# Cross-attention: where the row-maximum matmuls sit in the tensor engine's block schedule, and the slots they are spread over

A Trainium2 kernel in raw Bass, reviewed for correctness before it was run.

## The reference

~~~python
import numpy as np
import jax
import jax.numpy as jnp
def _softmax(x, axis=-1):
    return jax.nn.softmax(x, axis=axis)
def _gelu(x):
    return jax.nn.gelu(x, approximate=True)
def _silu(x):
    return jax.nn.silu(x)
def _sigmoid(x):
    return jax.nn.sigmoid(x)
def _layernorm(x, axis=-1, eps=1e-05):
    m = jnp.mean(x, axis=axis, keepdims=True)
    v = jnp.var(x, axis=axis, keepdims=True)
    return (x - m) / jnp.sqrt(v + eps)
def _scatter_add(tgt, idx, src, axis=0):
    return tgt.at[idx].add(src)
def _segment_sum(src, seg, n):
    return jax.ops.segment_sum(src, seg, n)
kernel_name = 'mk_decoder_postln_d1_seqx_r4_a0d5a2'
def setup_inputs(seed: int=0):
    np.random.seed(seed)
    _w = jnp.asarray
    def _rec_inputs():
        import jax
        import jax.numpy as jnp
        _rk = jax.random.key(seed)
        x = 7.22e-05 + 1 * jax.random.normal(jax.random.fold_in(_rk, 1), (4, 512, 512), jnp.float32)
        _lenS = 512 - jax.random.randint(jax.random.fold_in(_rk, 7), (4,), 0, max(1, 512 // 4) + 1, jnp.int32)
        _lenS2 = 1024 - jax.random.randint(jax.random.fold_in(_rk, 8), (4,), 0, max(1, 1024 // 4) + 1, jnp.int32)
        _ctx_2048P = jax.random.normal(jax.random.fold_in(_rk, 11), (4, 16, 512), jnp.float32)
        _ctx_2048c = jax.random.dirichlet(jax.random.fold_in(_rk, 511), 0.3 * jnp.ones((16,), jnp.float32), (4, 1024))
        _ctx_2048t = jnp.einsum('bsk,bkd->bsd', _ctx_2048c, _ctx_2048P)
        _ctx_2048t = _ctx_2048t * jax.lax.rsqrt(jnp.mean(jnp.square(_ctx_2048t)) + 1e-12) * 0.953939
        ctx_2048 = 4.13588e-05 + 0.999923 * (_ctx_2048t + 0.3 * jax.random.normal(jax.random.fold_in(_rk, 611), (4, 1024, 512), jnp.float32))
        _validS = jnp.arange(512)[None, :] < _lenS[:, None]
        _validS2 = jnp.arange(1024)[None, :] < _lenS2[:, None]
        _causal = jnp.tril(jnp.ones((512, 512), dtype=bool))
        mask_BxS2_bf1 = jnp.ones((4, 1024), dtype=bool)
        return (x, ctx_2048, mask_BxS2_bf1)
    x, ctx_2048, mask_BxS2_bf1 = _rec_inputs()
    def _L0_attn_setup():
        import jax, jax.numpy as jnp
        import numpy as np
        H = 16
        key = jax.random.key(seed)
        ks = jax.random.split(key, 9)
        L, N, E, I = (512, 2, 512, 512)
        s = 0.02
        return {'query': jax.random.normal(ks[0], (L, N, E), jnp.float32), 'q_proj': jax.random.normal(ks[1], (I, E), jnp.float32) * s, 'q_bias': jax.random.normal(ks[2], (I,), jnp.float32) * s, 'k_proj': jax.random.normal(ks[3], (I, E), jnp.float32) * s, 'k_bias': jax.random.normal(ks[4], (I,), jnp.float32) * s, 'v_proj': jax.random.normal(ks[5], (I, E), jnp.float32) * s, 'v_bias': jax.random.normal(ks[6], (I,), jnp.float32) * s, 'out_proj': jax.random.normal(ks[7], (E, I), jnp.float32) * s, 'out_bias': jax.random.normal(ks[8], (E,), jnp.float32) * s}
    _L0_attn_all = _L0_attn_setup()
    _L0_attn_in = {k: v for k, v in _L0_attn_all.items() if k in ('q_proj', 'q_bias', 'k_proj', 'k_bias', 'v_proj', 'v_bias', 'out_proj', 'out_bias')}
    del _L0_attn_all
    def _L0_xattn_setup():
        import jax, jax.numpy as jnp
        import numpy as np
        import math
        D_MODEL = 512
        N_Q_HEADS = 16
        N_KV_HEADS = 4
        HEAD_DIM = D_MODEL // N_Q_HEADS
        B = 4
        S = 256
        def _alibi_slopes(num_heads):
            n = 2 ** int(math.floor(math.log2(num_heads)))
            m0 = 2.0 ** (-8.0 / n)
            return m0 ** jnp.arange(1, n + 1, dtype=jnp.float32)
        key = jax.random.key(seed)
        ks = jax.random.split(key, 8)
        xavier = lambda k, fi, fo: jax.random.normal(k, (fi, fo), jnp.float32) * math.sqrt(2.0 / (fi + fo))
        return {'query': jax.random.normal(ks[0], (B, S, D_MODEL), jnp.float32), 'key': jax.random.normal(ks[1], (B, S, D_MODEL), jnp.float32), 'value': jax.random.normal(ks[2], (B, S, D_MODEL), jnp.float32), 'mask': jnp.ones((B, S), dtype=bool), 'Wq': xavier(ks[3], D_MODEL, N_Q_HEADS * HEAD_DIM), 'Wk': xavier(ks[4], D_MODEL, N_KV_HEADS * HEAD_DIM), 'Wv': xavier(ks[5], D_MODEL, N_KV_HEADS * HEAD_DIM), 'Wo': xavier(ks[6], D_MODEL, D_MODEL)}
    _L0_xattn_all = _L0_xattn_setup()
    _L0_xattn_in = {k: v for k, v in _L0_xattn_all.items() if k in ('Wq', 'Wk', 'Wv', 'Wo')}
    del _L0_xattn_all
    def _L0_ffn_setup():
        import jax, jax.numpy as jnp
        import numpy as np
        ACT_BITS = 8
        EPS = 1e-05
        def act_quant(x, bits=ACT_BITS):
            qb = float(2 ** (bits - 1))
            scale = qb / jnp.clip(jnp.max(jnp.abs(x), axis=-1, keepdims=True), EPS)
            xq = jnp.clip(jnp.round(x * scale), -qb, qb - 1) / scale
            return x + jax.lax.stop_gradient(xq - x)
        def weight_quant(w):
            scale = 1.0 / jnp.clip(jnp.mean(jnp.abs(w)), EPS)
            wq = jnp.clip(jnp.round(w * scale), -1.0, 1.0) / scale
            return w + jax.lax.stop_gradient(wq - w)
        def fwht(x):
            shape = x.shape
            n = shape[-1]
            x = x.reshape(-1, n)
            h = 1
            while h < n:
                x = x.reshape(-1, n // (2 * h), 2, h)
                a, b = (x[..., 0, :], x[..., 1, :])
                x = jnp.stack([a + b, a - b], axis=-2).reshape(-1, n)
                h *= 2
            return (x * (1.0 / np.sqrt(n)).astype(np.float32)).reshape(shape)
        def bitlinear(x, w):
            return jnp.einsum('bsh,oh->bso', act_quant(x), weight_quant(w))
        def h_bitlinear(x, w):
            return jnp.einsum('bsh,oh->bso', act_quant(fwht(x)), weight_quant(w))
        key = jax.random.key(seed)
        k1, k2, k3, k4 = jax.random.split(key, 4)
        H, I = (512, 2048)
        B, S = (4, 512)
        std_in = 1.0 / np.sqrt(H)
        std_mid = 1.0 / np.sqrt(I)
        return {'x': jax.random.normal(k1, (B, S, H), dtype=jnp.float32), 'w_gate': jax.random.normal(k2, (I, H), dtype=jnp.float32) * std_in, 'w_up': jax.random.normal(k3, (I, H), dtype=jnp.float32) * std_in, 'w_down': jax.random.normal(k4, (H, I), dtype=jnp.float32) * std_mid}
    _L0_ffn_all = _L0_ffn_setup()
    _L0_ffn_in = {k: v for k, v in _L0_ffn_all.items() if k in ('w_gate', 'w_up', 'w_down')}
    del _L0_ffn_all
    return {'x': x, 'ctx_2048': ctx_2048, 'mask_BxS2_bf1': mask_BxS2_bf1, 'L0_attn_q_proj': _L0_attn_in['q_proj'], 'L0_attn_q_bias': _L0_attn_in['q_bias'], 'L0_attn_k_proj': _L0_attn_in['k_proj'], 'L0_attn_k_bias': _L0_attn_in['k_bias'], 'L0_attn_v_proj': _L0_attn_in['v_proj'], 'L0_attn_v_bias': _L0_attn_in['v_bias'], 'L0_attn_out_proj': _L0_attn_in['out_proj'], 'L0_attn_out_bias': _L0_attn_in['out_bias'], 'L0_xattn_Wq': _L0_xattn_in['Wq'], 'L0_xattn_Wk': _L0_xattn_in['Wk'], 'L0_xattn_Wv': _L0_xattn_in['Wv'], 'L0_xattn_Wo': _L0_xattn_in['Wo'], 'L0_ffn_w_gate': _L0_ffn_in['w_gate'], 'L0_ffn_w_up': _L0_ffn_in['w_up'], 'L0_ffn_w_down': _L0_ffn_in['w_down']}
def reference(x, ctx_2048, mask_BxS2_bf1, L0_attn_q_proj, L0_attn_q_bias, L0_attn_k_proj, L0_attn_k_bias, L0_attn_v_proj, L0_attn_v_bias, L0_attn_out_proj, L0_attn_out_bias, L0_xattn_Wq, L0_xattn_Wk, L0_xattn_Wv, L0_xattn_Wo, L0_ffn_w_gate, L0_ffn_w_up, L0_ffn_w_down):
    import jax
    import jax.numpy as jnp
    def _L0_attn_ref(query, q_proj, q_bias, k_proj, k_bias, v_proj, v_bias, out_proj, out_bias):
        import jax, jax.numpy as jnp
        import numpy as np
        H = 16
        L, N, E = query.shape
        h = H
        d = q_proj.shape[0] // h
        scale = d ** (-0.5)
        def split_heads(x):
            return x.reshape(L, N, h, d).transpose(1, 2, 0, 3)
        q = split_heads(query @ q_proj.T + q_bias) * scale
        k = split_heads(query @ k_proj.T + k_bias)
        v = split_heads(query @ v_proj.T + v_bias)
        scores = jnp.einsum('nhld,nhkd->nhlk', q, k)
        causal = jnp.tril(jnp.ones((L, L), dtype=bool))
        scores = jnp.where(causal, scores, jnp.float32(-10000.0))
        attn = jax.nn.softmax(scores, axis=-1)
        ctx = jnp.einsum('nhlk,nhkd->nhld', attn, v)
        ctx = ctx.transpose(2, 0, 1, 3).reshape(L, N, h * d)
        return ctx @ out_proj.T + out_bias
    def _L0_xattn_ref(query, key, value, mask, Wq, Wk, Wv, Wo):
        import jax, jax.numpy as jnp
        import numpy as np
        import math
        D_MODEL = 512
        N_Q_HEADS = 16
        N_KV_HEADS = 4
        HEAD_DIM = D_MODEL // N_Q_HEADS
        B = 4
        S = 256
        def _alibi_slopes(num_heads):
            n = 2 ** int(math.floor(math.log2(num_heads)))
            m0 = 2.0 ** (-8.0 / n)
            return m0 ** jnp.arange(1, n + 1, dtype=jnp.float32)
        b, q_len, d = query.shape
        kv_len = key.shape[1]
        G = N_KV_HEADS
        Hpg = N_Q_HEADS // G
        dh = HEAD_DIM
        Q = (query @ Wq).reshape(b, q_len, G, Hpg, dh)
        K = (key @ Wk).reshape(b, kv_len, G, dh)
        V = (value @ Wv).reshape(b, kv_len, G, dh)
        Q = Q / math.sqrt(dh)
        scores = jnp.einsum('bqghd,bkgd->bghqk', Q, K)
        rel = jnp.arange(kv_len, dtype=jnp.float32)[None, :] - jnp.arange(q_len, dtype=jnp.float32)[:, None]
        m = _alibi_slopes(N_Q_HEADS).reshape(1, G, Hpg, 1, 1)
        scores = scores + m * rel[None, None, None]
        neg = jnp.finfo(scores.dtype).min
        scores = jnp.where(mask[:, None, None, None, :], scores, neg)
        w = jax.nn.softmax(scores, axis=-1)
        out = jnp.einsum('bghqk,bkgd->bqghd', w, V)
        out = out.reshape(b, q_len, G * Hpg * dh)
        return out @ Wo
    def _L0_ffn_ref(x, w_gate, w_up, w_down):
        import jax, jax.numpy as jnp
        import numpy as np
        ACT_BITS = 8
        EPS = 1e-05
        def act_quant(x, bits=ACT_BITS):
            qb = float(2 ** (bits - 1))
            scale = qb / jnp.clip(jnp.max(jnp.abs(x), axis=-1, keepdims=True), EPS)
            xq = jnp.clip(jnp.round(x * scale), -qb, qb - 1) / scale
            return x + jax.lax.stop_gradient(xq - x)
        def weight_quant(w):
            scale = 1.0 / jnp.clip(jnp.mean(jnp.abs(w)), EPS)
            wq = jnp.clip(jnp.round(w * scale), -1.0, 1.0) / scale
            return w + jax.lax.stop_gradient(wq - w)
        def fwht(x):
            shape = x.shape
            n = shape[-1]
            x = x.reshape(-1, n)
            h = 1
            while h < n:
                x = x.reshape(-1, n // (2 * h), 2, h)
                a, b = (x[..., 0, :], x[..., 1, :])
                x = jnp.stack([a + b, a - b], axis=-2).reshape(-1, n)
                h *= 2
            return (x * (1.0 / np.sqrt(n)).astype(np.float32)).reshape(shape)
        def bitlinear(x, w):
            return jnp.einsum('bsh,oh->bso', act_quant(x), weight_quant(w))
        def h_bitlinear(x, w):
            return jnp.einsum('bsh,oh->bso', act_quant(fwht(x)), weight_quant(w))
        gate = bitlinear(x, w_gate)
        up = bitlinear(x, w_up)
        intermediate = jax.nn.silu(gate) * up
        return h_bitlinear(intermediate, w_down)
    x = _layernorm(x + _L0_attn_ref(x, L0_attn_q_proj, L0_attn_q_bias, L0_attn_k_proj, L0_attn_k_bias, L0_attn_v_proj, L0_attn_v_bias, L0_attn_out_proj, L0_attn_out_bias), axis=-1)
    x = _layernorm(x + _L0_xattn_ref(x, ctx_2048, ctx_2048, mask_BxS2_bf1, L0_xattn_Wq, L0_xattn_Wk, L0_xattn_Wv, L0_xattn_Wo), axis=-1)
    x = _layernorm(x + _L0_ffn_ref(x, L0_ffn_w_gate, L0_ffn_w_up, L0_ffn_w_down), axis=-1)
    return x
_drawn_inputs = setup_inputs
def setup_inputs(seed=0):
    import zlib
    import numpy as np
    out = dict(_drawn_inputs(seed))
    spreads = {}
    factors = {'L0_attn_q_proj': 3.892,
     'L0_attn_q_bias': 39.293,
     'L0_attn_k_proj': 3.911,
     'L0_attn_k_bias': 64.0,
     'L0_attn_v_bias': 6.883,
     'L0_attn_out_bias': 3.52}
    for name, (base, spread) in spreads.items():
        noise = np.random.default_rng([zlib.crc32(name.encode()), seed]).standard_normal(out[name].shape)
        drawn = base * np.exp(spread * noise) if base else spread * noise
        out[name] = jnp.asarray(drawn.astype(out[name].dtype))
    for name, factor in factors.items():
        out[name] = (out[name] * factor).astype(out[name].dtype)
    return out
~~~

## The kernel before

This version passed the check below.

Parts that the change does not touch are left out, as marked.

~~~python
import numpy as np
import concourse.bass as bass
from concourse import mybir
from contextlib import ExitStack
F32 = mybir.dt.float32
BF16 = mybir.dt.bfloat16
U8 = mybir.dt.uint8
ACT = mybir.ActivationFunctionType
ALU = mybir.AluOpType
AX = mybir.AxisListType
P = 128
B, S, D = 4, 512, 512
S2 = 1024
H, DH = 16, 32
G = 4
HPG = H // G
I = 2048
KT = D // P
NT = S // P
KVT = S2 // P
MI = I // P
EPS = 1e-5
SCALE = DH ** -0.5
MAGIC = 1.5 * 2.0 ** 23
MASKED = -2.0 ** 100
def self_attention(nc, A, x_sb):
    with ExitStack() as ctx:
        def sb(name, shape, dt=F32):
            return ctx.enter_context(nc.sbuf_tensor("a_" + name, shape, dt))
        def sem(name):
            return ctx.enter_context(nc.semaphore("a_" + name))
# ... lines 32 to 57 left out
        ps_qkv = [ctx.enter_context(nc.psum_tensor(f"a_ps_qkv{n}", [P, D], F32)) for n in range(4)]
        ps_t = ctx.enter_context(nc.psum_tensor("a_ps_t", [P, D], F32))
        ps_o = [ctx.enter_context(nc.psum_tensor(f"a_ps_o{n}", [P, D], F32)) for n in range(2)]
# ... lines 61 to 77 left out
        ROWS = 11
        STEPS_ATT = 4 + 3 * (3 + 9)
        STEPS_LN = B * 4 + 1 + B
        NRING = len(ps_qkv)
# ... lines 82 to 137 left out
        def _(pe):
            def project(i, b, first=False):
                for w in range(3):
                    n = 3 * b + w
                    if not first or n >= NRING:
                        pe.wait_ge(qkv_taken, 3 * B * i + n - NRING + 1)
                    for k in range(KT):
                        last = nc.tensor.matmul(slot(i, n), xT[:, k, b, :], w_qkv[:, k, w * D:(w + 1) * D],
                                                start=k == 0, stop=k == KT - 1)
                    last.then_inc(qkv_done, 1)
            def slot(i, n):
                return ps_qkv[n % 4][:]
            def transpose(i):
# ... lines 151 to 189 left out
        def _(dve):
# ... lines 191 to 196 left out
            def count(ins, other):
                ins.then_inc(other, 1)
            def row(i, b, first=False):
                for w in range(3):
                    n = 3 * b + w
# ... lines 202 to 205 left out
                q, k, v = (qkv[:, w] for w in range(3))
                if not first:
                    dve.wait_ge(t_done, B * i)
                if b == 0:
# ... lines 210 to 232 left out
                dve.wait_ge(ctx_ready, B * i + b + 1)
            def norm(i):
                dve.wait_ge(xn_in, 16 * i + 16)
                for b in range(B):
# ... lines 237 to 239 left out
                    link(nc.vector.tensor_tensor(y[:, b, :], y[:, b, :], b_out[:], ALU.add))
                    link(nc.vector.bn_stats(stats[:, b, :], y[:, b, :]))
                link(nc.vector.tensor_tensor(mean[:], stats[:, :, 1], stats[:, :, 4], ALU.add))
                link(nc.vector.tensor_tensor(dif[:], stats[:, :, 1], stats[:, :, 4], ALU.subtract))
                link(nc.vector.tensor_tensor(sq[:], dif[:], dif[:], ALU.mult))
                link(nc.vector.tensor_tensor(var[:], stats[:, :, 2], stats[:, :, 5], ALU.add))
                nc.vector.scalar_tensor_tensor(out=var[:], in0=sq[:], scalar=D / 4.0, in1=var[:], op0=ALU.mult,
                                               op1=ALU.add).then_inc(var_ready, 1)
                link(nc.vector.tensor_scalar(mean[:], mean[:], 0.5, None, ALU.mult))
                dve.wait_ge(std_done, i + 1)
                link(nc.vector.reciprocal(rstd[:], std[:]))
                for b in range(B):
                    link(nc.vector.tensor_scalar(
                        x_sb[:, bass.ds(B * i + b, 1), :].rearrange("p o c -> p (o c)"), y[:, b, :],
                        mean[:, b:b + 1], rstd[:, b:b + 1], ALU.subtract, ALU.mult))
            dve.wait_ge(consts_in, 48)
            for b in range(B):
                row(0, b, True)
            start[0] += done[0]
            done[0] = 0
            def tile(i):
                row(i, 0)
                row(i, 1)
                norm(i - 1)
                row(i, 2)
                row(i, 3)
            tile(1)
            per = done[0]
            start0 = start[0] + per
            with dve.Fori(2, NT) as i:
                start[0] = start0 + (i - 2) * per
                done[0] = 0
                tile(i)
            start[0] = start0 + (NT - 2) * per
            done[0] = 0
            norm(NT - 1)
MASK_ROW = 9
def cross_schedule(turn):
    slots = {n: [] for n in range(BLOCKS + 1)}
    if turn != "first":
        slots[1].append(("den", G - 1, "before"))
        for t in range(NT):
            slots[4 + t].append(("out", t, "before"))
        slots[STD_SLOT + 2].append(("norm", 0, "before"))
    for m in range(MX):
        slots[5 + m * 23 // MX].append(("mx", 1, m))
        if turn != "last":
            slots[BLOCKS // 2 + 4 + m * 23 // MX].append(("mx", 0, m))
    slots[29].append(("ext", 1, 0))
    for u in range(G - 1):
        slots[(u + 1) * BPU + 1].append(("den", u, "now"))
    if turn != "last":
        for kind, n, at in (("T", 0, 11), ("T", 1, 12), ("T", 2, 13), ("T", 3, 14), ("Q", 0, 15), ("Q", 1, 16), ("Q", 2, 18),
                            ("Q", 3, 19), ("K", 0, 21), ("K", 1, 23), ("V", 0, 25), ("V", 1, 27)):
            slots[at].append((kind, n, 0))
        slots[60].append(("ext", 0, 0))
    else:
        slots[BLOCKS].append(("den", G - 1, "end"))
        slots[BLOCKS] += [("out", t, "end") for t in range(NT)] + [("norm", 0, "end")]
    return slots
def job_numbers(slots):
    names = [j for n in sorted(slots) for j in slots[n] if j[0] not in ("mx", "norm")]
    return {j: n for n, j in enumerate(names)}
HALF_HEADS = H // 2
BPU = 2 * KVT
BLOCKS = G * BPU
MX = HALF_HEADS * NT * 2
STD_SLOT = 8
RING = 4
FIRST = [("T", t, 0) for t in range(NT)] + [("Q", g, 0) for g in range(G)] + [("K", c, 0) for c in range(2)] \
    + [("V", c, 0) for c in range(2)]
def cross_attention(nc, A, x_sb):
    with ExitStack() as ctx:
        def sb(name, shape, dt=F32):
            return ctx.enter_context(nc.sbuf_tensor("c_" + name, shape, dt))
        def sem(name):
            return ctx.enter_context(nc.semaphore("c_" + name))
        wq = sb("wq", [P, KT, D])
        wk = sb("wk", [P, KT, P])
        wv = sb("wv", [P, KT, P])
        wo = sb("wo", [P, KT, D])
        ident = sb("ident", [P, P])
        ident_b = sb("ident_b", [P, P], BF16)
        ones = sb("ones", [P, DH])
        eps = sb("eps", [P, 1])
        mask = sb("mask", [B, S2], U8)
        mask_b = sb("mask_b", [B, S2], BF16)
        mask_rows = nc.dram_tensor("mask_rows", [B, S2], BF16, kind="Internal").ap()
        ctxT = sb("ctxT", [P, KT, S2])
        xcur = sb("xcur", [P, NT, D])
        xT = sb("xT", [P, KT, S])
        y = xT
        full = sb("full", [P, 2, S])
        q_hi = sb("q_hi", [P, G, S], BF16)
        q_mid = sb("q_mid", [P, G, S], BF16)
        q_lo = sb("q_lo", [P, G, S], BF16)
        k_hi = sb("k_hi", [P, S2], BF16)
        k_mid = sb("k_mid", [P, S2], BF16)
        k_lo = sb("k_lo", [P, S2], BF16)
        v_next = sb("v_next", [P, KVT, P])
        v = sb("v", [P, KVT, P])
        q1 = sb("q1", [P, 2, HALF_HEADS, S], BF16)
        q2 = sb("q2", [P, 2, HALF_HEADS, S], BF16)
        k1 = sb("k1", [P, 2, 2, S2], BF16)
        k2 = sb("k2", [P, 2, 2, S2], BF16)
        probs = sb("probs", [P, RING, 2 * S])
        acc = sb("acc", [P, HPG, S])
        cT = sb("cT", [P, G, S])
        rden = sb("rden", [P, S])
        mx_parts = sb("mx_parts", [P, NT * HALF_HEADS, 2])
        mx = sb("mx", [P, NT * HALF_HEADS])
        mx_rest = sb("mx_rest", [P, NT * HALF_HEADS])
        mx_split = sb("mx_split", [P, NT * HALF_HEADS, 3], BF16)
# ... lines 353 to 360 left out
        ps_s = [ctx.enter_context(nc.psum_tensor(f"c_ps_s{n}", [P, 2 * S], F32)) for n in range(2)]
        ps_mx = [ctx.enter_context(nc.psum_tensor(f"c_ps_mx{n}", [P, S], F32)) for n in range(2)]
        ps_pv = ctx.enter_context(nc.psum_tensor("c_ps_pv", [P, S], F32))
        ps_job = ctx.enter_context(nc.psum_tensor("c_ps_job", [P, S], F32))
# ... lines 365 to 374 left out
        max_in = [sem(f"max_in{h}") for h in range(2)]
        s_done = sem("s_done")
        exp_done = sem("exp_done")
        summed = sem("summed")
# ... lines 379 to 392 left out
        ADDS = G * (KVT - 2) * 2
        TURNS = ("first", "middle", "last")
        SLOTS = {turn: cross_schedule(turn) for turn in TURNS}
        JOBS = {turn: job_numbers(SLOTS[turn]) for turn in TURNS}
        PRE = len(FIRST) + 1
        S1_IN, S2_IN, MAX_IN, CTX_IN = 16 * (3 * HPG + 3 * 2 + 2), 16 * (3 * HPG + 3 * 2), 16 * HALF_HEADS, 32
        def turn_of(b):
            return "middle" if not isinstance(b, int) else "first" if b == 0 else "last" if b == B - 1 else "middle"
        def job(b, name):
            first, middle = len(JOBS["first"]), len(JOBS["middle"])
            before = 0 if isinstance(b, int) and b == 0 else first + middle * (b - 1)
            return before + PRE + JOBS[turn_of(b)][name]
        def projected(b, kind, n):
            return FIRST.index((kind, n, 0)) if isinstance(b, int) and b == 0 else job(b - 1, (kind, n, 0))
        def summed_group(b, u):
            if u < G - 1:
                return job(b, ("den", u, "now"))
            return job(b, ("den", u, "end")) if turn_of(b) == "last" else job(b + 1, ("den", u, "before"))
        def block_of(n):
            return n // BPU, n % BPU // 2, n % 2
# ... lines 413 to 417 left out
        def _(sp):
# ... lines 419 to 454 left out
            def batch(b):
                later = not isinstance(b, int)
                last = turn_of(b) == "last"
                value = sp.snap if later else (lambda count: count)
                loads_used = value(projected(b, "V", 1) + 1)
                scores_before = value(BLOCKS * b)
                rows_1 = value(job(b, ("ext", 1, 0)) + 1)
                this = value(b)
                if not last:
                    following = value(b + 1)
                    parts_next = value(6 * b + 12)
                    scores_half = value(BLOCKS * b + BLOCKS // 2)
                    rows_0 = value(job(b, ("ext", 0, 0)) + 1)
                    sp.wait_ge(job_done, loads_used)
                    load(following)
                if later or b:
                    sp.wait_ge(s_done, scores_before)
                stack(this, 1)
                sp.wait_ge(job_taken, rows_1)
                send_max(this, 1)
                if not last:
                    sp.wait_ge(s_done, scores_half)
                    sp.wait_ge(split_ready, parts_next)
                    stack(following, 0)
# ... lines 479 to 485 left out
        def _(pool):
            nc.gpsimd.memset(q2[96:128], 0.0).then_inc(q2_zeroed, 1)
            pool.wait_ge(q2_zeroed, 1)
            def batch(b):
                for n in range(BLOCKS):
                    u, kt, p = block_of(n)
                    if kt in (0, KVT - 1):
                        continue
                    pool.wait_ge(exp_done, BLOCKS * b + n + 1)
                    to = acc[:, 2 * p:2 * p + 2, :]
                    p_new = probs[:, n % RING, :].rearrange("p (h s) -> p h s", h=2)
                    if kt == 1:
                        if p == 0 and u:
                            pool.wait_ge(job_done, summed_group(b, u - 1) + 1)
                        elif p == 0 and turn_of(b) != "first":
                            pool.wait_ge(job_done, job(b, ("den", G - 1, "before")) + 1)
                        old = probs[:, (n - 2) % RING, :].rearrange("p (h s) -> p h s", h=2)
# ... lines 503 to 511 left out
        def _(act):
# ... lines 513 to 516 left out
            for half in range(2):
                act.dma_start(k1[96:128, half], A["k1_ext"]).then_inc(consts_in, 16)
                act.dma_start(k2[96:128, half], A["k2_ext"]).then_inc(consts_in, 16)
            def take(kind, n, at, after_copy=None, after_norms=None):
                act.wait_ge(job_done, at + 1)
                if kind == "T":
                    if n == 0 and after_norms is not None:
                        act.wait_ge(x_ready, NT * after_norms)
                    nc.scalar.copy(xT[:, :, n * P:(n + 1) * P],
                                   ps_job[:].rearrange("p (k t) -> p k t", k=KT)).then_inc(job_taken, 1)
                elif kind == "V":
                    if after_copy is not None:
                        act.wait_ge(v_ready, after_copy)
                    nc.scalar.copy(v_next[:, 4 * n:4 * n + 4, :],
                                   ps_job[:].rearrange("p (k c) -> p k c", k=4)).then_inc(job_taken, 1)
                elif kind == "ext":
                    nc.scalar.copy(mx_rows[:, n, :], ps_job[:].bitcast(BF16)[0:3 * HALF_HEADS, 0:S]).then_inc(job_taken, 1)
            def take_parts(b, kind, n, at):
# ... lines 535 to 545 left out
            def take_v(b):
                if not isinstance(b, int) or b:
                    act.wait_ge(job_taken, projected(b, "V", 1) + 1)
                nc.scalar.copy(v[:], v_next[:]).then_inc(v_ready, 1)
            def side(b, slot):
                for kind, n, m in SLOTS[turn_of(b)][slot]:
                    if kind in ("Q", "K"):
                        take_parts(b + 1, kind, n, job(b, (kind, n, m)))
                    elif kind in ("T", "V"):
                        take(kind, n, job(b, (kind, n, m)), b + 1,
                             None if isinstance(b, int) and b == 0 else b)
                    elif kind == "ext":
                        if n == 0:
                            act.wait_ge(max_in[0], MAX_IN * b + MAX_IN)
                        elif not isinstance(b, int) or b:
                            act.wait_ge(max_in[1], MAX_IN * b)
                        take(kind, n, job(b, (kind, n, m)))
# ... lines 563 to 573 left out
            def batch(b):
                for n in range(BLOCKS):
                    act.wait_ge(s_done, BLOCKS * b + n + 1)
                    if n >= RING:
                        old = n - RING
# ... lines 579 to 582 left out
                        else:
                            act.wait_ge(summed, ADDS * b + add_of(old))
                    elif turn_of(b) != "first":
                        old = n - RING
                        act.wait_ge(pv_done, G * KVT * b + old // 2 + 1)
# ... lines 588 to 592 left out
                    if n % BPU == 1 and n > BPU:
                        take_group(b, n // BPU - 1)
                    elif n == 1 and turn_of(b) != "first":
                        take_group(b - 1, G - 1)
                        take_v(b)
                    side(b, n)
                    if n == STD_SLOT and turn_of(b) != "first":
                        root(b - 1)
                if turn_of(b) == "last":
                    take_group(b, G - 1)
                    side(b, BLOCKS)
                    root(b)
            def root(b):
# ... lines 606 to 613 left out
        def _(pe):
            def do_job(b, kind, n, at):
                if not (isinstance(at, int) and at == 0):
                    pe.wait_ge(job_taken, at)
                if kind == "T":
                    if n == 0:
                        pe.wait_ge(ctx_in, CTX_IN * b + CTX_IN)
                    for k in range(KT):
                        i = nc.tensor.transpose(ps_job[:, k * P:(k + 1) * P], xcur[:, n, k * P:(k + 1) * P], ident[:])
                elif kind == "Q":
                    for k in range(KT):
                        i = nc.tensor.matmul(ps_job[:], wq[:, k, n * P:(n + 1) * P], xT[:, k, :], start=k == 0, stop=k == KT - 1)
                elif kind == "K":
                    for k in range(KT):
                        i = nc.tensor.matmul(ps_job[:], wk[:, k, :], ctxT[:, k, n * S:(n + 1) * S],
                                             start=k == 0, stop=k == KT - 1)
                elif kind == "V":
                    for t in range(4):
                        for k in range(KT):
                            i = nc.tensor.matmul(ps_job[:, t * P:(t + 1) * P], ctxT[:, k, (4 * n + t) * P:(4 * n + t + 1) * P],
                                                 wv[:, k, :], start=k == 0, stop=k == KT - 1)
                elif kind == "ext":
                    pe.wait_ge(mx_split_ready, (2 * b + 1) if n == 0 else 2 * b + 2)
                    for t in range(NT):
                        i = nc.tensor.transpose(ps_job[:].bitcast(BF16)[0:3 * HALF_HEADS, t * P:(t + 1) * P],
                                                mx_split[:, t * HALF_HEADS:(t + 1) * HALF_HEADS, :]
                                                .rearrange("p h s -> p (h s)"), ident_b[:])
                elif kind == "den":
                    pe.wait_ge(summed, ADDS * b + (KVT - 2) * 2 * (n + 1))
                    for j in range(HPG):
                        nc.tensor.matmul(ps_job[32 * j:32 * j + 32, :], ones[:], acc[:, j, :], start=True, stop=False)
                    for j in range(HPG):
                        i = nc.tensor.matmul(ps_job[32 * j:32 * j + 32, :], ones[:],
                                             probs[:, (BPU - 2 + j // 2) % RING, (j % 2) * S:(j % 2 + 1) * S],
                                             start=False, stop=True)
                elif kind == "out":
                    if n == 0:
                        pe.wait_ge(group_ready, G * b + G)
                    for g in range(G):
                        i = nc.tensor.matmul(ps_job[:], cT[:, g, n * P:(n + 1) * P], wo[:, g, :], start=g == 0, stop=g == G - 1)
                i.then_inc(job_done, 1)
            def maxima(b, half, m):
                h, t, c = m // (2 * NT), m // 2 % NT, m % 2
                if m == 0:
                    pe.wait_ge(stack1_in[half], S1_IN * b + S1_IN)
                seq = 2 * MX * b + MX * half + m
                if m >= 2 or not (isinstance(b, int) and b == 0 and half == 0):
                    pe.wait_ge(mx_taken, seq - 1)
                nc.tensor.matmul(ps_mx[m % 2][:], q1[:, half, h, t * P:(t + 1) * P], k1[:, half, h // HPG, c * S:(c + 1) * S],
                                 start=True, stop=True).then_inc(mx_done, 1)
            def side(b, slot):
                for kind, n, m in SLOTS[turn_of(b)][slot]:
                    if kind == "mx":
                        maxima(b if n == 1 else b + 1, n, m)
                    elif kind != "norm":
                        following = kind in ("T", "Q", "K", "V") or (kind == "ext" and n == 0)
                        of = b + 1 if following else b - 1 if m == "before" else b
                        do_job(of, kind, n, job(b, (kind, n, m)))
            def values(b, t):
                u, kt = t // KVT, t % KVT
                pe.wait_ge(exp_done, BLOCKS * b + 2 * t + 2)
                if kt == 0 and (u or not isinstance(b, int) or b):
                    pe.wait_ge(pv_taken, G * b + u)
                if kt == 0 and u == 0:
                    pe.wait_ge(v_ready, b + 1)
                for j in range(HPG):
                    i = nc.tensor.matmul(ps_pv[32 * j:32 * j + 32, :], v[:, kt, 32 * u:32 * u + 32],
                                         probs[:, (2 * t + j // 2) % RING, (j % 2) * S:(j % 2 + 1) * S],
                                         start=kt == 0, stop=kt == KVT - 1)
                i.then_inc(pv_done, 1)
            def batch(b):
                for n in range(BLOCKS):
                    u, kt, p = block_of(n)
                    half = u // 2
                    if n % (BLOCKS // 2) == 0:
                        pe.wait_ge(stack1_in[half], S1_IN * b + S1_IN)
                        pe.wait_ge(stack2_in[half], S2_IN * b + S2_IN)
                        pe.wait_ge(max_in[half], MAX_IN * b + MAX_IN)
                    if n >= 2 or not isinstance(b, int) or b:
                        pe.wait_ge(exp_done, BLOCKS * b + n - 1)
                    for jj in range(2):
                        h = (u % 2) * HPG + 2 * p + jj
                        nc.tensor.matmul(ps_s[n % 2][:, jj * S:(jj + 1) * S], k1[:, half, u % 2, kt * P:(kt + 1) * P],
                                         q1[:, half, h, :], start=True, stop=False)
                        i = nc.tensor.matmul(ps_s[n % 2][:, jj * S:(jj + 1) * S], k2[:, half, u % 2, kt * P:(kt + 1) * P],
                                             q2[:, half, h, :], start=False, stop=True)
                    i.then_inc(s_done, 1)
                    if p == 1 and n > 1:
                        values(b, n // 2 - 1)
                    elif p == 1 and turn_of(b) != "first":
                        values(b - 1, BLOCKS // 2 - 1)
                    side(b, n)
                if turn_of(b) == "last":
                    values(b, BLOCKS // 2 - 1)
                    side(b, BLOCKS)
            pe.wait_ge(weights_in, 64)
            pe.wait_ge(consts_in, 16 * 8)
            pe.wait_ge(small_set, 2)
            for at, (kind, n, m) in enumerate(FIRST):
                do_job(0, kind, n, at)
            for m in range(MX):
                maxima(0, 0, m)
            do_job(0, "ext", 0, len(FIRST))
            batch(0)
            with pe.Fori(1, B - 1) as b:
                batch(b)
            batch(B - 1)
        @block.vector
        def _(dve):
            done, start = [0], [0]
            def link(ins):
                done[0] += 1
                ins.then_inc(step, 1)
                dve.wait_ge(step, start[0] + done[0])
            def split(b, kind, n):
                s = n if kind == "Q" else G + n
                hi, mid, lo = (t[:, n, :] for t in (q_hi, q_mid, q_lo)) if kind == "Q" else \
                    (t[:, n * S:(n + 1) * S] for t in (k_hi, k_mid, k_lo))
                dve.wait_ge(full_ready, 6 * b + s + 1)
                dve.wait_ge(job_taken, projected(b, kind, n) + 1)
                link(nc.vector.tensor_tensor(full[:, s % 2, :], full[:, s % 2, :], hi, ALU.subtract))
                link(nc.vector.tensor_copy(mid, full[:, s % 2, :]))
                nc.vector.tensor_tensor(lo, full[:, s % 2, :], mid, ALU.subtract).then_inc(split_ready, 1)
            def maxima(b, half, m):
                h, t, c = m // (2 * NT), m // 2 % NT, m % 2
                seq = 2 * MX * b + MX * half + m
                dve.wait_ge(mx_done, seq + 1)
                nc.vector.tensor_reduce(out=mx_parts[:, t * HALF_HEADS + h, c:c + 1], in_=ps_mx[m % 2][:], axis=AX.X,
                                        op=ALU.max).then_inc(mx_taken, 1)
            def split_max(b, half, sent=None):
                seq = 2 * MX * b + MX * half
                dve.wait_ge(mx_taken, seq + MX)
                parts = mx_split[:]
                link(nc.vector.tensor_tensor(mx[:], mx_parts[:, :, 0], mx_parts[:, :, 1], ALU.max))
                if sent is not None:
                    dve.wait_ge(job_done, sent + 1)
                link(nc.vector.tensor_scalar(parts[:, :, 0], mx[:], -1.0, None, ALU.mult))
                link(nc.vector.scalar_tensor_tensor(out=mx_rest[:], in0=mx[:], scalar=-1.0, in1=parts[:, :, 0],
                                                    op0=ALU.mult, op1=ALU.subtract))
                link(nc.vector.tensor_copy(parts[:, :, 1], mx_rest[:]))
# ... lines 754 to 764 left out
            def residual(b, t):
                at = job(b, ("out", t, "end")) if turn_of(b) == "last" else job(b + 1, ("out", t, "before"))
                dve.wait_ge(job_done, at + 1)
                nc.vector.tensor_tensor(y[:, t, :], ps_job[:], x_of(b, t), ALU.add).then_inc(job_taken, 1)
                dve.wait_ge(job_taken, at + 1)
                link(nc.vector.bn_stats(stats[:, t, :], y[:, t, :]))
            def variance(b):
# ... lines 772 to 775 left out
                nc.vector.scalar_tensor_tensor(out=var[:], in0=sq[:], scalar=D / 4.0, in1=var[:], op0=ALU.mult,
                                               op1=ALU.add).then_inc(var_ready, 1)
                link(nc.vector.tensor_scalar(mean[:], mean[:], 0.5, None, ALU.mult))
            def norm(b):
                dve.wait_ge(std_done, b + 1)
                link(nc.vector.reciprocal(rstd[:], std[:]))
# ... lines 782 to 784 left out
                dve.wait_ge(x_ready, NT * b + NT)
            def side(b, slot):
                for kind, n, m in SLOTS[turn_of(b)][slot]:
                    if kind == "mx":
                        maxima(b if n == 1 else b + 1, n, m)
                        if m == MX - 1:
                            if n == 0:
                                split_max(b + 1, 0, job(b, ("ext", 1, 0)))
                            elif turn_of(b) == "first":
                                split_max(b, 1, PRE - 1)
                            else:
                                split_max(b, 1, job(b - 1, ("ext", 0, 0)))
                    elif kind in ("Q", "K"):
                        split(b + 1, kind, n)
                    elif kind == "den":
                        group(b - 1 if m == "before" else b, n)
                    elif kind == "out":
                        of = b - 1 if m == "before" else b
                        residual(of, n)
                        if n == NT - 1:
                            variance(of)
                    elif kind == "norm":
                        norm(b - 1 if m == "before" else b)
            def batch(b):
                for n in range(BLOCKS + 1):
                    side(b, n)
            dve.wait_ge(consts_in, 16 * 8)
# ... lines 812 to 814 left out
            for kind, n, m in FIRST:
                if kind in ("Q", "K"):
                    split(0, kind, n)
            for m in range(MX):
                maxima(0, 0, m)
            split_max(0, 0)
            start[0] += done[0]
            done[0] = 0
            batch(0)
            first = start[0] + done[0]
            per = 6 + 2 * 6 + 2 * 4 + NT
            with dve.Fori(1, B - 1) as b:
                start[0] = first + (b - 1) * per
                done[0] = 0
                batch(b)
            assert done[0] == per, done[0]
            start[0] = first + (B - 2) * per
            done[0] = 0
            batch(B - 1)
def quantize_weights(nc, A, w_sb, w_mean):
    with ExitStack() as ctx:
        def sb(name, shape, dt=F32):
            return ctx.enter_context(nc.sbuf_tensor("w_" + name, shape, dt))
        def sem(name):
            return ctx.enter_context(nc.semaphore("w_" + name))
        N = D * I // P
# ... lines 841 to 844 left out
        ps = ctx.enter_context(nc.psum_tensor("w_ps", [P, 512], F32))
# ... lines 846 to 875 left out
        def _(dve):
            nc.vector.memset(ones[:], 1.0).then_inc(ones_set, 1)
            for m in range(3):
# ... lines 879 to 888 left out
                dve.wait_ge(biased, m + 1)
                nc.vector.tensor_scalar(w_sb[m][:], w, MAGIC, None, ALU.subtract).then_inc(written, 1)
def feed_forward(nc, A, x_sb, w_sb, w_mean, out):
    with ExitStack() as ctx:
        def sb(name, shape, dt=F32):
            return ctx.enter_context(nc.sbuf_tensor("f_" + name, shape, dt))
        def sem(name):
            return ctx.enter_context(nc.semaphore("f_" + name))
        TILES = NT * B
        CH = I // D
# ... lines 899 to 940 left out
        ps_g = ctx.enter_context(nc.psum_tensor("f_ps_g", [P, D], F32))
        ps_u = ctx.enter_context(nc.psum_tensor("f_ps_u", [P, D], F32))
        ps_y = ctx.enter_context(nc.psum_tensor("f_ps_y", [P, I], F32))
        ps_job = [ctx.enter_context(nc.psum_tensor(f"f_ps_job{n}", [P, D], F32)) for n in range(2)]
# ... lines 945 to 965 left out
        SMALL = 10
        block = ctx.enter_context(nc.Block())
        LAST_TURNS = 2
# ... lines 969 to 974 left out
        FILL = 3
        BANK = {"mixed": (0, 1, 0, 1), "x": (0,), "y": (1, 0), "down": (1,)}
# ... lines 977 to 1101 left out
        def _(pe):
            def bank_free(j, kind, n=0):
                if (kind, n) == ("mixed", 1):
                    if not isinstance(j, int) or j:
                        pe.wait_ge(down_taken, j)
                elif (kind, n) == ("mixed", 0):
                    pe.wait_ge(job_taken, taken_at(j, "mixed", 0))
                else:
# ... lines 1110 to 1113 left out
                    pe.wait_ge(job_taken, taken_at(j, *before) + 1)
            def transpose_x(j, p, segment=None):
                pe.wait_ge(xq_ready, j + 1)
                if segment is not None:
                    bank_free(segment, "x")
                elif j:
                    pe.wait_ge(job_taken, j)
                for k in range(KT):
# ... lines 1122 to 1192 left out
        def _(dve):
# ... lines 1194 to 1200 left out
            def quantize_x(j, p):
# ... lines 1202 to 1207 left out
                link(nc.vector.tensor_scalar(x_rounded[:], x_of(j), x_rec[:, c], MAGIC, ALU.mult, ALU.add))
                link(nc.vector.tensor_scalar(gate_scale[:, c], x_step[:, c], w_mean[:, 0:1], None, ALU.mult))
                if not isinstance(j, int) or j >= 2:
                    dve.wait_ge(job_done, before_x(j))
# ... lines 1212 to 1217 left out
            def hidden(j, p, chunks=range(CH)):
# ... lines 1219 to 1224 left out
                if chunks[-1] == CH - 1:
                    dve.wait_ge(h_ready, CH * j + CH)
                    link(nc.vector.tensor_scalar(h_scale[:, p:p + 1], x_step[:, p:p + 1], up_scale[:, 0:1], None, ALU.mult))
            def stages(j, p):
                for s in range(2):
# ... lines 1230 to 1235 left out
            def scales(j, p):
# ... lines 1237 to 1240 left out
                link(nc.vector.reciprocal(y_rec[:, c], y_abs[:, c]))
                link(nc.vector.tensor_scalar(y_step[:, c], y_abs[:, c], down_scale[:, 0:1], None, ALU.mult))
                nc.vector.tensor_scalar(y_scale[:, c], y_rec[:, c], h_scale[:, c], 128.0, ALU.mult, ALU.mult)\
                    .then_inc(scale_ready, 1)
# ... lines 1245 to 1249 left out
            def residual(j, p):
# ... lines 1251 to 1256 left out
                nc.vector.bn_stats(stats[:, p, :], z[:, p, :]).then_inc(stats_ready, 1)
            def norm(j, p):
                dve.wait_ge(rstd_step, SMALL * j + SMALL)
                if not isinstance(j, int) or j >= 2:
# ... lines 1261 to 1263 left out
            def turn(i):
# ... lines 1265 to 1269 left out
                for p in range(2):
# ... lines 1271 to 1274 left out
                    if some or j >= 1:
                        norm(j - 1, 1 - p)
                    scales(j, p)
                    if some or j + 2 < TILES:
# ... lines 1279 to 1289 left out
            nc.vector.memset(one_dth[:], 1.0 / D).then_inc(small_set, 1)
            link(nc.vector.tensor_scalar(up_scale[:], w_mean[:, 1:2], float(np.float32(1.0 / np.sqrt(I))), None, ALU.mult))
            link(nc.vector.tensor_scalar(down_scale[:], w_mean[:, 2:3], 1.0 / 128, None, ALU.mult))
            quantize_x(0, 0)
            quantize_x(1, 1)
# ... lines 1295 to 1301 left out
            PER_TURN = 2 * (4 + 1 + 5)
# ... lines 1303 to 1309 left out
def build(nc, A, out):
    with ExitStack() as ctx:
        x_sb = ctx.enter_context(nc.sbuf_tensor("x_sb", [P, NT * B, D], F32))
        self_attention(nc, A, x_sb)
        cross_attention(nc, A, x_sb)
        w_sb = [ctx.enter_context(nc.sbuf_tensor(f"w_{n}", [P, D * I // P], BF16)) for n in ("gate", "up", "down")]
        w_mean = ctx.enter_context(nc.sbuf_tensor("w_mean", [P, 3], F32))
        quantize_weights(nc, A, w_sb, w_mean)
        feed_forward(nc, A, x_sb, w_sb, w_mean, out)
def kernel(**inputs):
# ... lines 1320 to 1365 left out
    for name, a in arrays.items():
        a = _np.ascontiguousarray(a)
        maps["in_" + name] = a
        A[name] = nc.dram_tensor("in_" + name, a.shape, _mybir.dt.from_np(a.dtype), kind="ExternalInput").ap()
    out = nc.dram_tensor("out_0", (B, S, D), F32, kind="ExternalOutput").ap()
# ... lines 1371 to 1374 left out
~~~

## The change

The row-maximum matmuls of the cross-attention are spread over 24 slots per half instead of 23, with `MX_SPAN` and `MX_FROM` naming the window. Within a block the tensor engine no longer issues a slot's maxima together at the end. One follows each head's pair of score matmuls, and any remaining one follows the value matmuls. This gives VectorE time to reduce one `ps_mx` bank while TensorE does useful work, so TensorE waits less on `mx_taken`.

~~~diff
--- before.py
+++ after.py
@@ -281,11 +281,11 @@
         for t in range(NT):
             slots[4 + t].append(("out", t, "before"))
         slots[STD_SLOT + 2].append(("norm", 0, "before"))
     for m in range(MX):
-        slots[5 + m * 23 // MX].append(("mx", 1, m))
+        slots[MX_FROM[1] + m * MX_SPAN // MX].append(("mx", 1, m))
         if turn != "last":
-            slots[BLOCKS // 2 + 4 + m * 23 // MX].append(("mx", 0, m))
+            slots[MX_FROM[0] + m * MX_SPAN // MX].append(("mx", 0, m))
     slots[29].append(("ext", 1, 0))
     for u in range(G - 1):
         slots[(u + 1) * BPU + 1].append(("den", u, "now"))
     if turn != "last":
@@ -303,8 +303,10 @@
 HALF_HEADS = H // 2
 BPU = 2 * KVT
 BLOCKS = G * BPU
 MX = HALF_HEADS * NT * 2
+MX_SPAN = 24
+MX_FROM = (BLOCKS // 2 + 4, 5)
 STD_SLOT = 8
 RING = 4
 FIRST = [("T", t, 0) for t in range(NT)] + [("Q", g, 0) for g in range(G)] + [("K", c, 0) for c in range(2)] \
     + [("V", c, 0) for c in range(2)]
@@ -660,13 +662,14 @@
                 if m >= 2 or not (isinstance(b, int) and b == 0 and half == 0):
                     pe.wait_ge(mx_taken, seq - 1)
                 nc.tensor.matmul(ps_mx[m % 2][:], q1[:, half, h, t * P:(t + 1) * P], k1[:, half, h // HPG, c * S:(c + 1) * S],
                                  start=True, stop=True).then_inc(mx_done, 1)
+            def some_maxima(b, slot, first, end):
+                for kind, half, m in [j for j in SLOTS[turn_of(b)][slot] if j[0] == "mx"][first:end]:
+                    maxima(b if half == 1 else b + 1, half, m)
             def side(b, slot):
                 for kind, n, m in SLOTS[turn_of(b)][slot]:
-                    if kind == "mx":
-                        maxima(b if n == 1 else b + 1, n, m)
-                    elif kind != "norm":
+                    if kind not in ("mx", "norm"):
                         following = kind in ("T", "Q", "K", "V") or (kind == "ext" and n == 0)
                         of = b + 1 if following else b - 1 if m == "before" else b
                         do_job(of, kind, n, job(b, (kind, n, m)))
             def values(b, t):
@@ -696,13 +699,16 @@
                         nc.tensor.matmul(ps_s[n % 2][:, jj * S:(jj + 1) * S], k1[:, half, u % 2, kt * P:(kt + 1) * P],
                                          q1[:, half, h, :], start=True, stop=False)
                         i = nc.tensor.matmul(ps_s[n % 2][:, jj * S:(jj + 1) * S], k2[:, half, u % 2, kt * P:(kt + 1) * P],
                                              q2[:, half, h, :], start=False, stop=True)
-                    i.then_inc(s_done, 1)
+                        if jj:
+                            i.then_inc(s_done, 1)
+                        some_maxima(b, n, jj, jj + 1)
                     if p == 1 and n > 1:
                         values(b, n // 2 - 1)
                     elif p == 1 and turn_of(b) != "first":
                         values(b - 1, BLOCKS // 2 - 1)
+                    some_maxima(b, n, 2, None)
                     side(b, n)
                 if turn_of(b) == "last":
                     values(b, BLOCKS // 2 - 1)
                     side(b, BLOCKS)
~~~

## The check

The check is the build for the chip, then a run in the instruction-level simulator with its race detector on. The run must end, and the outputs must be finite and agree with the reference within bounds. The ways it can end:

A. it passes
B. a data race: two accesses to the same memory (SBUF, PSUM or DRAM) that nothing orders, a PSUM bank conflict among them
C. a semaphore race: a wait that different increments can meet, or an increment or clear that is not ordered with a wait and can change what the wait sees
D. deadlock or hang: instructions wait on each other for ever, whether the build finds the cycle, the simulator stops, or the run times out
E. NaN or inf turns up in an output or on the way
F. wrong values: finite, but they differ from the reference by more than the check allows
G. a read of memory that was never written or still holds another tile's data, or an access out of bounds
H. the build refuses the kernel: no space, an operand or instruction that the hardware rules do not allow, or a check of the builder such as low-precision accumulation
I. the chip stops the program with an error

## The review, before the run

**Slot arithmetic.** `MX` is 64 and `BLOCKS` is 64. `m * 24 // 64` runs from 0 to 23, so half 1 fills slots 5 to 28 and half 0 fills slots 36 to 59. The `ext` jobs at 29 and 60 still come after the last maximum. Each slot holds two or three maxima: slot 5 has m = 0, 1, 2, slot 6 has 3, 4, 5, and slot 7 has 6, 7. `MX_FROM` is defined below `cross_schedule` but read only when it is called.

**Score groups and PSUM.** `ps_s` takes four banks, `ps_mx` two, `ps_pv` one and `ps_job` one, eight in all. A maximum placed between the two `jj` groups writes its own bank after the first group has closed. `s_done` still rises once per block, on the `jj == 1` matmul. Safe.

**q1/k1 reuse.** `m == 0` still waits for `stack1_in[half]`. `stack` for the next batch waits on `s_done` counts that come after the relevant maxima. Safe.

**ps_mx reuse.** Maximum `seq` waits `mx_taken >= seq - 1`, so a bank is rewritten only after its previous reduction. There is no race, but the third maximum of a slot needs the first one of the same slot already reduced.

**Order on TensorE against VectorE.** This place deserves the least trust. The diff changes the tensor engine's order only, as far as the order inside a slot goes. VectorE's `side` still walks `SLOTS[...]` in append order. For turns other than "first", `cross_schedule` appends `("out", t, "before")` to slots 4 to 7 before it appends any `mx`. VectorE's slot 5 is therefore out 1, mx 0, mx 1, mx 2. The old TensorE `side` had the same order. The new one runs every maximum of the slot first, including `some_maxima(b, n, 2, None)`, and only then `side(b, n)` with out 1.

Batch 1, slot 5, with numbers:
- For half 1, `seq` = 128 + 64 + m. TensorE issues m = 0 (seq 192, wait 191) and m = 1 (seq 193, wait 192). All 192 earlier maxima are reduced by then, so both go.
- `values` follows, and needs only `exp_done`.
- m = 2 has seq 194 and waits `mx_taken >= 193`. VectorE must have reduced m = 0 of this slot.
- VectorE finished out 0 in slot 4. In slot 5 it first enters `residual(b - 1, 1)`, which does `dve.wait_ge(job_done, at + 1)` for out 1.
- That `job_done` increment comes from `do_job` in `side(b, 5)`, which TensorE reaches only after m = 2.

TensorE waits for VectorE's reduction of m = 0, and VectorE waits for TensorE's out 1. No other engine increments `mx_taken` for that maximum or `job_done` for that job. The cycle is closed. ScalarE then stalls on `s_done` for block 6, and the pool and DMA queues stall behind it. Slot 6 (out 2; m = 3, 4, 5) has the same shape. Slot 7 has only two maxima and would pass.

Batch 0 is not affected, because the "first" turn has no `out` jobs. The run gets through self-attention and batch 0, then stops in the first trip of the `Fori`.

**Other slots with mixed jobs.** `den` "now" (17, 33, 49) and the Q and K jobs are appended after the maxima, so VectorE takes the maxima first, as TensorE now does. `norm` in slot 10 waits for `std_done`. ScalarE produces that at slot 8 from `var_ready`, which does not depend on slot 10's maxima. `ext` shares no slot with maxima. All safe.

**Numerics and operands.** The same matmuls run with the same operands and flags, and no new buffers appear. Nothing here points to a wrong value, an unwritten read or a build refusal. The waits are manual semaphores between engine streams, so the stall should appear when the simulator stops making progress.

Chances: A 3%, B 1%, C 1%, D 93%, E 0%, F 1%, G 0%, H 1%, I 0%.

Forecast: D.

## The result

The version deadlocked.

~~~text
DeadlockException: Deadlock detected!
simulate(): machine quiescent with 7 timeline(s) still parked — deadlock:
  core 0 I-10802: parked on SemWait { wait: SyncWait { sync_type: semaphore, id: 136, ant_name: Some("c_job_done"), wait_mode: sem_ge_reg, wait_value: None, wait_reg: Some("DVE_tmp_7214") }, receive_overhead_ns: 11 }
  core 0 I-1387: parked on SemWait { wait: SyncWait { sync_type: semaphore, id: 137, ant_name: Some("c_job_taken"), wait_mode: sem_ge_reg, wait_value: None, wait_reg: Some("SP_tmp_1384") }, receive_overhead_ns: 0 }
  core 0 I-1691: parked on SemWait { wait: SyncWait { sync_type: semaphore, id: 132, ant_name: Some("c_exp_done"), wait_mode: sem_ge_reg, wait_value: None, wait_reg: Some("Pool_tmp_1687") }, receive_overhead_ns: 8 }
  core 0 I-2555: parked on SemWait { wait: SyncWait { sync_type: semaphore, id: 131, ant_name: Some("c_s_done"), wait_mode: sem_ge_reg, wait_value: None, wait_reg: Some("Activation_tmp_2551") }, receive_overhead_ns: 4 }
  core 0 I-4656: parked on DeviceAcquire { device: Engine { engine: PE, component: WAIT_STAGE }, role: OTHER, parts: DeviceParts { mask: 65535, mode: 0 } }
  core 0 I-4656: parked on SemWait { wait: SyncWait { sync_type: semaphore, id: 140, ant_name: Some("c_mx_taken"), wait_mode: sem_ge_reg, wait_value: None, wait_reg: Some("PE_tmp_4653") }, receive_overhead_ns: 29 }
  core 0 I-4658: parked on DeviceAcquire { device: Engine { engine: PE, component: WAIT_STAGE }, role: OTHER, parts: DeviceParts { mask: 65535, mode: 0 } }
  Core 0: PE waits for DVE, DVE waits for PE.
  The program has branches, so an instruction said to be still to come may never run.
  Core 0: PE is stuck at I-4656 (Matmult, kernel.py:664): c_mx_taken (Sem140) is 192 and must be >= 193. DVE I-7236 (TensorReduce, kernel.py:747) would add 1, but comes 5 instructions after I-10802, where DVE is stuck; 191 more instructions would add to it.
  Core 0: DVE is stuck at I-10802 (FusedRegOps, just before kernel.py:774): c_job_done (Sem136) is 32 and must be >= 33. PE I-4587 (Matmult, kernel.py:648) adds 1 on each pass of its loop, and PE is stuck in that loop at I-4656; 35 more instructions would add to it.
  Core 0: SP is stuck at I-1387 (DMACopy, kernel.py:446): c_job_taken (Sem137) is 32 and must be >= 49. ACT I-2609 (TensorCopy, kernel.py:527) would add 1, but comes 27 instructions after I-2555, where ACT is stuck; 35 more instructions would add to it.
[cut]
~~~

## The repair

A later version passed the same check. Against the failing version:

~~~diff
--- before.py
+++ after.py
@@ -290,19 +290,19 @@
         slots[(u + 1) * BPU + 1].append(("den", u, "now"))
     if turn != "last":
         for kind, n, at in (("T", 0, 11), ("T", 1, 12), ("T", 2, 13), ("T", 3, 14), ("Q", 0, 15), ("Q", 1, 16), ("Q", 2, 18),
                             ("Q", 3, 19), ("K", 0, 21), ("K", 1, 23), ("V", 0, 25), ("V", 1, 27)):
             slots[at].append((kind, n, 0))
         slots[60].append(("ext", 0, 0))
     else:
         slots[BLOCKS].append(("den", G - 1, "end"))
         slots[BLOCKS] += [("out", t, "end") for t in range(NT)] + [("norm", 0, "end")]
-    return slots
+    return {n: sorted(slots[n], key=lambda j: j[0] != "mx") for n in slots}
 def job_numbers(slots):
     names = [j for n in sorted(slots) for j in slots[n] if j[0] not in ("mx", "norm")]
     return {j: n for n, j in enumerate(names)}
 HALF_HEADS = H // 2
 BPU = 2 * KVT
 BLOCKS = G * BPU
 MX = HALF_HEADS * NT * 2
 MX_SPAN = 24
 MX_FROM = (BLOCKS // 2 + 4, 5)
~~~

## Why

**The fault.** Two engines walk the same slot list in different orders. VectorE's `side` still goes through `for kind, n, m in SLOTS[turn_of(b)][slot]` in append order. In the failing version TensorE issues every maximum of a slot first, ending with `some_maxima(b, n, 2, None)`, and only then runs the other jobs in `side(b, n)`. For turns other than "first", `cross_schedule` appends `("out", t, "before")` to slots 4 to 7 before any `mx`. Slot 4 holds no maxima, so the orders disagree in slots 5 to 7.

**Which slot it was.** `MX` is 64. `m * MX_SPAN // MX` gives 0 for m = 0, 1, 2, so slot 5 holds out 1 and three maxima.
- VectorE's order is out 1, m0, m1, m2.
- TensorE's order is m0, m1, `values`, m2, out 1.

**The TensorE side.** In the first trip of the `Fori` (b = 1), half 1 has `seq` = 128 + 64 + m. All 192 earlier maxima are reduced, so m0 (wait 191) and m1 (wait 192) go. m2 has `seq` 194 and waits for 193, that is, for the reduction of m0. The tool prints "c_mx_taken (Sem140) is 192 and must be >= 193".

**The VectorE side.** `PRE` is 13 and the "first" turn numbers 17 jobs, so batch 1 starts at job 30. Job 30 is `den` 3, 31 is out 0 and 32 is out 1. `residual` does `dve.wait_ge(job_done, at + 1)`, which is 33. The tool prints "is 32 and must be >= 33".

**Waiter and holder in code order.** VectorE stands before out 1, and its reduction of m0 comes later in its stream ("5 instructions after I-10802"). TensorE stands before m2, and out 1 comes later in its stream. Each holds what the other wants. ScalarE (`c_s_done`), pool (`c_exp_done`) and SP (`c_job_taken`, 32 against 49, job 48 being `ext` 1) wait further down the same chain.

**Reading the message.** The instruction named as the adder to `c_job_done`, at kernel.py:648, is by line count from the hunk header the `den` matmul, not out 1. This pass's `den` from slot 1 is job 30, already among the 32 counted. The increment that would end the wait is out 1's, later in TensorE's stream.

**The repair.** One line: `return {n: sorted(slots[n], key=lambda j: j[0] != "mx") for n in slots}`. The sort is stable and puts the maxima first. VectorE then reduces m0, m1 and m2 before it waits for out 1, which is TensorE's order, so the cycle is gone. This cures the fault, and the repaired version passed. `job_numbers` skips "mx", and the other jobs keep their relative order, so every `job_done` and `job_taken` target is unchanged.

**What had nothing to do with it.** The span of 24 is not the cause: with 23, slot 5 also gets m = 0, 1, 2, so the new TensorE order would close the same cycle (not run). Placing a maximum after each score pair is also harmless in itself, since the first two of a slot need no reduction from that slot. Calling `side(b, n)` before `some_maxima(b, n, 2, None)` should break the cycle too (not run).

**Not settled.** Slot 6 has out 2 and three maxima and the same shape, but the run never reached it.

## On a chip

It would hang on a chip too, though this was not run there. The two waits are ordinary semaphore waits, and the Trainium skill's "TensorE: Matmul & The Clock Gate" says that matmuls stay in program order and that VectorE's queue is strict FIFO, so neither engine can step past its wait. The skill's "Debugging Trainium Hangs" names an unsatisfiable set of semaphore waits as a cause of kernel hangs.

## The review in hindsight

The review was right, with the right slot and the right numbers. The deciding step was to notice that "The diff changes the tensor engine's order only" and then to write out VectorE's slot 5 as "out 1, mx 0, mx 1, mx 2" from the append order in `cross_schedule`. Setting the third maximum's wait of 193 beside `residual`'s wait for out 1 closed the cycle, and the tool later printed exactly that threshold.

It also separated the turns correctly: the "first" turn has no `out` jobs, so batch 0 runs and the stall falls in the first trip of the `Fori`. Its check of the slots that mix maxima with `den`, Q and K held as well: the sort leaves their order as it was, and the repaired version passed. Its remark on `norm` in slot 10 was not tested, since the failing run stopped before that slot and the sort moves `norm` behind the maxima. It did not compute the `job_done` target; that sum (33) would have tied the forecast to the second half of the tool's message too. There is no real flaw.

## What to carry to other kernels

When two engines walk one shared job list and a change reorders one walker, write out both orders for every slot that holds more than one kind of job. Look for a job that waits on the other engine's earlier answer in the same slot: with two banks, only the third maximum of a slot needed a reduction from that slot. Check each variant of the schedule, because the first turn here had no `out` jobs and could not show the fault. In a deadlock report, compute the target counts yourself, since the instruction named as an adder may belong to another pass of the loop.
